# A change to a kernel

A Trainium2 kernel in raw Bass. Each change is traced through the code before it is run; then its result is given, and at the end why.

## The inputs

From the reference program:

~~~python
kernel_name = 'mk_hybrid_d2_jaxref_r8_9fb59e'
~~~

The reference program's inputs, by name, type and shape:

~~~text
L0_attn_a_x: float32 [8, 512, 128]
L0_attn_a_Wq: float32 [128, 128]
L0_attn_a_bq: float32 [128]
L0_attn_a_Wk: float32 [128, 128]
L0_attn_a_bk: float32 [128]
L0_attn_a_Wv: float32 [128, 128]
L0_attn_a_bv: float32 [128]
L0_attn_b_Wq: float32 [128, 128]
L0_attn_b_bq: float32 [128]
L0_attn_b_Wk: float32 [128, 128]
L0_attn_b_bk: float32 [128]
L0_attn_b_Wv: float32 [128, 128]
L0_attn_b_bv: float32 [128]
L0_attn_b_Wo: float32 [128, 128]
L0_attn_b_bo: float32 [128]
L0_attn_b_rel_table: float32 [255, 8]
L0_ffn_fast_b: float32 [16, 16]
L0_ffn_w_fc: float32 [512, 128]
L0_ffn_w_proj: float32 [128, 512]
L0_ffn_u: float32 [512, 16]
L0_ffn_v: float32 [16, 128]
L0_ffn_gate: float32 []
L1_attn_a_Wq: float32 [64, 64]
L1_attn_a_Wk: float32 [64, 64]
L1_attn_a_Wv: float32 [64, 64]
L1_attn_a_Wo: float32 [128, 64]
L1_attn_a_bo: float32 [128]
L1_attn_b_w_in: float32 [384, 128]
L1_attn_b_b_in: float32 [384]
L1_attn_b_w_out: float32 [128, 128]
L1_attn_b_b_out: float32 [128]
L1_ffn_W_base: float32 [128, 128]
L1_ffn_b_base: float32 [128]
L1_ffn_W_enc: float32 [8, 128, 32]
L1_ffn_b_enc: float32 [8, 32]
L1_ffn_W_dec: float32 [8, 32, 128]
L1_ffn_b_dec: float32 [8, 128]
L1_ffn_W_down: float32 [8, 128, 64]
L1_ffn_b_down: float32 [8, 64]
L1_ffn_W_up: float32 [8, 64, 128]
L1_ffn_b_up: float32 [8, 128]
L1_ffn_connected_idx: int32 [8]
~~~

## The kernel

This version passes the check below. Parts that the changes do not touch are left out, as marked.

~~~python
from contextlib import ExitStack
import concourse.bass as bass
from concourse import mybir
ALU = mybir.AluOpType
ACT = mybir.ActivationFunctionType
AX = mybir.AxisListType
F32 = mybir.dt.float32
BF16 = mybir.dt.bfloat16
I32 = mybir.dt.int32
P = 128
B, T, E = 8, 512, 128
NT = T // P
H = 16
HG, HPG = 4, 4
HT = T // 2
QU = 4
NU = HG * 2 * QU
COLS = HPG * HT // QU
POS, FULL, WINDOW = 0, 1, 2
DHEAD = (8, 4, 8)
A_UNITS = (((0, 0, 1), (1, 1, 2)), ((2, 0, 3),), ((3, 0, 4),))
RING = 3
HID = 512
FT = HID // P
RANK = 16
NA, AH, AR = 8, 32, 64
MAXLEN = 128
NREL = 2 * MAXLEN - 1
IB = 64
TAPS = 4
DELTAS = (192, 128, 64, 0, -64, -128)
RTL = 512
RWC = DELTAS[0] + TAPS - 1 + P + MAXLEN
ROWS = 64
SLOTS_Q = (0, 1, 2, 0, 1, 0)
SLOTS_K = (0, 0, 0, 1, 1, 2)
VC = 16
PREP_AT = 0
NEG = -1e30
EPS = 1e-5
PACK = AR + E + 1
PREP_SECTIONS = (
# ... lines 43 to 45 left out
SECTIONS = (
# ... lines 47 to 53 left out
OFF = {}
WCOLS = 0
# ... lines 56 to 58 left out
PREP_COLS = 0
# ... lines 60 to 62 left out
MISC = frozenset(("turnx", "a_v", "a_q", "a_k", "a_out", "proj_v", "proj_q", "proj_k", "spread", "weigh", "renorm", "unturn",
                  "outproj", "hidden", "ffn_out", "enc", "dec", "total", "down", "up"))
LAGS = {"norm_a": 1, "norm_b": 1, "norm_c": 1, "newton": 0.5, "normalise": 0.5, "turnx": 3, "rest": 0, "ffn_out": 4, "down": 3}
DVE_LINKS = {"norm_a": NT, "norm_b": NT, "norm_c": 4, "newton": 3, "rest": 1, "a_out": 1, "renorm": 1, "bias": 1, "pick": 1, "select": 1}
POOL_LINKS = {"rest": 1}
class Event:
    def __init__(self, kind, args, counts):
        self.kind, self.args, self.c = kind, args, counts
def banks_of(u):
    return 2 if u[0] == "mha" and u[1] != WINDOW else 1
class Section:
    def __init__(self, base, trips=1):
        self.base, self.trips, self.c, self.events, self.marks = dict(base), trips, {}, [], {}
        self.filled = []
    def add(self, kind, *args):
        c = self.c
        if kind == "shift":
            c["banks"] = c.get("banks", 0) + banks_of(args)
        for k, n in ((kind, 1), ("misc", int(kind in MISC)), ("dve", DVE_LINKS.get(kind, 0)),
                     ("pool", POOL_LINKS.get(kind, 0))):
            if n:
                c[k] = c.get(k, 0) + n
        self.events.append(Event(kind, args, dict(c)))
    def after(self):
        return {k: self.base.get(k, 0) + self.trips * self.c.get(k, 0) for k in set(self.base) | set(self.c)}
def norm_events(x):
    return [("norm_a", x), ("norm_b",), ("norm_c",)] + [("newton", i) for i in range(3)] + [("normalise", x)]
def head_events(b):
    ffn = [*norm_events("xa"), ("turnx", "xnT")]
    ffn += [("hidden", t) for t in range(FT)] + [("ffn_out", "xa")]
    norm = [*norm_events("xa"), ("turnx", "xnT0")]
    first = [("load", b), *norm_events("xin"), ("turnx", "xnT"),
             ("a_v",), ("a_q",), ("a_k",)]
    return first, ffn + norm + proj_events(POS) + [("repeat", 0), ("spread", 0, 0), ("spread", 0, 1)]
def proj_events(a):
    return [("proj_q", a), ("proj_k", a), ("rest", a), ("proj_v", a), ("middle", a), ("low", a)]
def out_events(a, src, dst):
    return [("bias", a, src, dst), ("unturn", a), ("outproj", a, dst)]
def routed_events(x):
    ev = [*norm_events(x), ("turnx", "xnT")]
    ev += [("enc", 0), ("enc", 1)] + [("dec", n) for n in range(NA)] + [("total",)]
    ev += [("pick", n) for n in range(1, 9)] + [("select", n) for n in range(NA - 1)] + [("selected",), ("down",), ("up", x)]
    return ev
def mid1_events():
    ev = out_events(POS, "xa", "xb") + [*norm_events("xb"), ("turnx", "xnT")]
    ev += [("hidden", t) for t in range(FT)] + [("ffn_out", "xb")]
    return ev + [*norm_events("xb"), ("turnx", "xnT")] + proj_events(FULL)
def mid2_events():
    ev = out_events(FULL, "xb", "xc") + routed_events("xc")
    return ev + [*norm_events("xc"), ("turnx", "xnT")] + proj_events(WINDOW)
def tail_events(b):
    return out_events(WINDOW, "xc", "xout"), routed_events("xout") + [("store", b)]
def lag(e):
    if e == ("norm_a", "xin"):
        return 6
    return LAGS.get(e[0], 3 if e[0] in MISC else 0.3)
def pipeline(sec, units, light):
    steps = len(units) + 4 if units else 0
    due = {}
    for lo, hi, events in light:
        total, at, slot = sum(lag(e) for e in events[1:]), 0, 0
        for m, e in enumerate(events):
            at += lag(e) if m else 0
            slot = max(slot, int(3 * lo + 3 * (hi - lo) * at / max(total, 1)))
            if e[0] not in MISC:
                slot += (2 - slot) % 3
            due.setdefault(slot, []).append(e)
    last = max([steps - 1] + [k // 3 for k in due])
    marks = sec.marks
    for k in range(last + 1):
        if k < len(units):
            u = units[k]
            need = 0
            if u[0] == "a":
                need = marks["a_k"]
            elif u[1] == POS and u[2] % QU == 0:
                need = marks["spread", u[2] // QU]
            m = len(sec.filled)
            sec.filled.append(((sec.filled[-1][0] if m else 0) + banks_of(u), banks_of(u)))
            if m >= RING:
                before = sec.filled[m - RING]
            else:
                before = (m + 1 - RING, 1) if sec.base else None
            sec.add("scores", *u, before, need)
        for e in due.get(3 * k, []):
            add_light(sec, e)
        if 0 <= k - 2 < len(units):
            sec.add("shift", *units[k - 2])
            marks[units[k - 2]] = sec.c["banks"]
        heavy = []
        if 0 <= k - 3 < len(units) and units[k - 3][0] == "mha":
            _, a, u = units[k - 3]
            if u % QU == QU - 1:
                heavy.append(("weigh", a, u // QU, marks[units[k - 3]]))
        if 0 <= k - 4 < len(units) and units[k - 4][0] == "mha":
            _, a, u = units[k - 4]
            if u % (2 * QU) == 2 * QU - 1:
                heavy.append(("renorm", a, u // (2 * QU)))
        if k < len(units) and units[k][0] == "mha" and units[k][1] == POS:
            u = units[k][2]
            nxt = u // QU + 1
            if nxt < 2 * HG and u % QU in (0, 1):
                heavy.append(("spread", nxt, u % QU))
                if u % QU == 1 and nxt % 2 == 1 and nxt + 1 < 2 * HG:
                    heavy.append(("repeat", nxt // 2 + 1))
        for e in due.get(3 * k + 1, []):
            add_light(sec, e)
        if 0 <= k - 1 < len(units):
            sec.add("turn", *units[k - 1])
        for e in heavy + due.get(3 * k + 2, []):
            add_light(sec, e)
def add_light(sec, e):
    if e[0] == "norm_a":
        e = e + (sec.marks.get("x", 0),)
    if e[0] == "a_out":
        e = e + (sec.marks[("a", next(i for i, segs in enumerate(A_UNITS) for s in segs if s[0] == e[1]))],)
    if e[0] == "store":
        e = e + (sec.marks["x"],)
    if e[0] in ("rest", "pick"):
        e = e + (sec.marks["proj_k" if e[0] == "rest" else "total"],)
    sec.add(*e)
    if e[0] in ("a_out", "outproj", "ffn_out", "up"):
        sec.marks["x"] = sec.c["misc"]
    if e[0] in ("a_k", "proj_k", "total"):
        sec.marks[e[0]] = sec.c["misc"]
    if e[0] == "spread":
        sec.marks["spread", e[1]] = sec.c["misc"]
def plan():
    mha = [[("mha", a, u) for u in range(NU)] for a in range(3)]
    single = [("a", i) for i in range(len(A_UNITS))]
    outs = [("a_out", t) for t in range(NT)]
    def iteration(sec, tail, head, nxt):
        light = []
        units = list(mha[FULL])
        if head is not None:
            first, rest = head_events(head)
            units = units[:8] + single + units[8:]
            light += [(0, 7, first), (11, 13, outs), (14, len(units) - 2, rest)]
        full_done = len(units) + 4
        if nxt:
            units += mha[POS] + mha[WINDOW]
            pos_done = len(units) - NU + 4
            mid2_to = pos_done - 6
        else:
            mid2_to = full_done + 30
        if tail is not None:
            outs_, rest = tail_events(tail)
            light.append((full_done - 2, full_done, outs_))
        light.append((full_done + 1, mid2_to, mid2_events()))
        if nxt:
            mid1_to = pos_done + 16 if tail is not None else len(units)
            light.append((pos_done, mid1_to, mid1_events()))
            if tail is not None:
                light.append((mid1_to + 1, len(units) + 2, rest))
        pipeline(sec, units, light)
        if not nxt:
            pipeline(sec, mha[WINDOW], [(0, 20, rest)])
    sections = []
    sec = Section({})
    first, rest = head_events(0)
    for e in first:
        add_light(sec, e)
    pipeline(sec, single, [(5, 6, outs), (7, 8, rest)])
    pipeline(sec, mha[POS], [])
    for e in mid1_events():
        add_light(sec, e)
    iteration(sec, None, 1, True)
    sections.append(sec)
    sec = Section(sec.after(), trips=B - 2)
    iteration(sec, 0, 2, True)
    sections.append(sec)
    sec = Section(sec.after())
    iteration(sec, B - 2, None, False)
    for part in tail_events(B - 1):
        for e in part:
            add_light(sec, e)
    sections.append(sec)
    return sections
def build(nc: bass.Bass, x: bass.AP, packed: bass.AP, cidx: bass.AP, out: bass.AP):
    relpad = nc.dram_tensor("relpad_scratch", (8, RTL), F32, kind="Internal").ap()
    sections = plan()
    with ExitStack() as ctx:
        def sb(name, shape, dt=F32):
            return ctx.enter_context(nc.sbuf_tensor(name, shape, dt))
        def sem(name):
            return ctx.enter_context(nc.semaphore(name))
        W = sb("W", [P, WCOLS])
        PT = sb("PT", [P, 2, NT * HPG * HT])
        PREP = PT[:, :, :].rearrange("p u n -> p (u n)")[:, 0:PREP_COLS]
        TERN = PT[:, :, :].rearrange("p u n -> p (u n)")[:, PREP_COLS:PREP_COLS + 5 * HID].rearrange(
            "p (n i) -> p n i", n=5)
        relrow = PT[:, :, :].rearrange("p u n -> p (u n)")[0:8, PREP_COLS + 5 * HID:PREP_COLS + 5 * HID + RTL]
        def w(name, rows=P):
            o, n = OFF[name]
            return W[0:rows, o:o + n] if o < WCOLS else PREP[0:rows, o - WCOLS:o - WCOLS + n]
# ... lines 258 to 273 left out
        X = {n: sb(n, [P, NT, E]) for n in ("xin", "xa", "xb", "xc", "xout")}
# ... lines 275 to 283 left out
        QF = sb("QF", [P, T])
        KF = sb("KF", [P, T])
        Q3 = sb("Q3", [P, 3, T], BF16)
        K3 = sb("K3", [P, 3, T], BF16)
        VA = sb("VA", [P, NT, E + 2])
        QOs = [sb(f"QO{i}", [P, H, T], BF16) for i in range(2)]
        KOs = [sb(f"KO{i}", [P, H, T], BF16) for i in range(2)]
        VO = [sb(f"VO{a}", [P, NT, H, VC]) for a in range(3)]
        WR = sb("WR", [P, HPG, 16, 8])
        QH = sb("QH", [P, 2, HPG, HT])
        MX = sb("MX", [P, RING, COLS], BF16)
        NM = sb("NM", [P, RING, 2])
        DG = sb("DG", [P, RING, 2, P], BF16)
        OS = sb("OS", [P, T])
        rec = sb("rec", [P, NT, HPG])
        AN = [sb(f"AN{a}", [P, NT, E]) for a in range(3)]
        ATT = sb("ATT", [E, T])
        Qrest, Krest = ATT, xn[:, :, :].rearrange("p t e -> p (t e)")
        arec = sb("arec", [P, 1])
        HB = sb("HB", [P, FT, T])
        EH, DF = HB[:, 0:2, :], HB[:, 2:4, :]
        PTA = HB[:, 0:len(A_UNITS), :]
        sq = sb("sq", [P, T], BF16)
        MID = sb("MID", [P, T])
        SEL = sb("SEL", [P, 2, PACK])
        LP = sb("LP", [P, NA])
        ch = sb("ch", [P, 8, NA])
        SB = ctx.enter_context(nc.psum_tensor("SB", [P, RING, 1024], F32))
        TB = ctx.enter_context(nc.psum_tensor("TB", [P, 1024], BF16))
        MB = ctx.enter_context(nc.psum_tensor("MB", [P, 512], F32))
# ... lines 314 to 325 left out
        misc_filled = sem("misc_filled")
        misc_read = sem("misc_read")
# ... lines 328 to 341 left out
        adapter_ready = sem("adapter_ready")
        class Walk:
            def __init__(self, sec, trip):
                self.sec, self.trip = sec, trip
            def n(self, ev, kind, back=0, times=1, before=0):
                return self.upto(ev.c.get(kind, 0) - back, kind, times, before)
            def upto(self, local, kind, times=1, before=0):
                v = (self.sec.base.get(kind, 0) + local) * times + before
                if self.trip is None:
                    return v
                assert v > 0, kind
                return self.trip * (self.sec.c[kind] * times) + v
            def ring(self, ev, kind, size):
                assert self.trip is None or self.sec.c[kind] % size == 0, (kind, self.sec.c[kind])
                return (self.sec.base.get(kind, 0) + ev.c[kind] - 1) % size
            def batch(self, b):
                return b if self.trip is None else self.trip + b
        def walk(eng, handlers):
            for sec in sections:
                if sec.trips == 1:
                    go = Walk(sec, None)
                    for ev in sec.events:
                        if ev.kind in handlers:
                            handlers[ev.kind](go, ev, *ev.args)
                else:
                    with eng.Fori(0, sec.trips) as trip:
                        go = Walk(sec, trip)
                        for ev in sec.events:
                            if ev.kind in handlers:
                                handlers[ev.kind](go, ev, *ev.args)
        def wait(eng, semaphore, value):
            if not isinstance(value, int) or value > 0:
                eng.wait_ge(semaphore, value)
        def unit(a, u):
            hg, hf, q = u // (2 * QU), u // QU % 2, u % QU
            if a == POS:
                h0, nh, i0, ni = HPG * hg, HPG, HT * hf + IB * q, IB
            elif a == FULL:
                h0, nh, i0, ni = HPG * hg + q, 1, HT * hf, HT
            else:
                h0, nh, i0, ni = HPG * hg + 2 * (q // 2), 2, HT * hf + P * (q % 2), P
            if a == WINDOW:
                t = i0 // P
                return h0, nh, i0, ni, {s: t - 1 + s for s in range(2) if t - 1 + s >= 0}
            return h0, nh, i0, ni, {s: s for s in range(NT)}
        def slot(r, nh=1):
            return SB[:, r, :].rearrange("p (t h i) -> p t h i", t=NT, h=nh)
        def pt(half):
            return PT[:, half % 2, :].rearrange("p (t h i) -> p t h i", t=NT, h=HPG)
        def operand(a, tensors):
            r0 = ROWS if a == FULL else 0
            return tensors[1 if a == WINDOW else 0], r0
        block = ctx.enter_context(nc.Block())
        @block.sync
        def _(sp):
# ... lines 397 to 407 left out
            sp.wait_ge(prep_pool, 2)
            for s, part in enumerate(SLOTS_K):
                sp.dma_start(relclip_c[8 * s:8 * s + 8, :], relparts[:, part, :]).then_inc(clip_loaded, 16)
            def rows_of(ap):
                return ap.rearrange("o (t p) e -> p (o t) e", p=P)
            def load(go, ev, b):
                wait(sp, misc_read, go.n(ev, "misc"))
                src = x[b:b + 1] if go.trip is None else x[bass.ds(go.batch(b), 1), :, :]
                sp.dma_start(X["xin"][:, :, :], rows_of(src)).then_inc(x_loaded, 16)
            def place(a, part, slots, tensors, src):
                dst, r0 = operand(a, tensors)
                d = DHEAD[a]
                for s in range(6):
                    if slots[s] == part:
                        r = r0 + d * s
                        sp.dma_start(dst[r:r + d, :, :], src[0:d * H, part, :]).then_inc(operands_in, 16)
            def proj_q(go, ev, a):
                wait(sp, misc_read, go.n(ev, "misc"))
                place(a, 0, SLOTS_Q, QOs, Q3)
            def proj_k(go, ev, a):
                wait(sp, misc_read, go.n(ev, "misc"))
                place(a, 0, SLOTS_K, KOs, K3)
            def middle(go, ev, a):
                wait(sp, q_parts, go.n(ev, "middle", times=2, before=-1))
                place(a, 1, SLOTS_Q, QOs, Q3)
                wait(sp, k_parts, go.n(ev, "middle", times=2, before=-1))
                place(a, 1, SLOTS_K, KOs, K3)
            def low(go, ev, a):
                wait(sp, q_parts, go.n(ev, "low", times=2))
                place(a, 2, SLOTS_Q, QOs, Q3)
                wait(sp, k_parts, go.n(ev, "low", times=2))
                place(a, 2, SLOTS_K, KOs, K3)
            def store(go, ev, b, mark):
                wait(sp, misc_read, go.upto(mark, "misc"))
                dst = out[b:b + 1] if go.trip is None else out[bass.ds(go.batch(b), 1), :, :]
                sp.dma_start(rows_of(dst), X["xout"][:, :, :]).then_inc(stored, 16)
            walk(sp, {"load": load, "proj_q": proj_q, "proj_k": proj_k, "middle": middle, "low": low, "store": store})
            sp.wait_ge(stored, 16 * B + 16)
        @block.gpsimd
        def _(pool):
# ... lines 448 to 477 left out
            pool.tensor_copy(relclip[:, :, :], relclip_c[:, :].unsqueeze(2).broadcast_to([ROWS, 2, P])
                             ).then_inc(prep_pool, 1)
            def rest(go, ev, a, mark):
                k = slice(0, DHEAD[a] * H)
                pool.wait_ge(misc_read, go.upto(mark, "misc"))
                pool.tensor_tensor(Krest[k, :], KF[k, :], K3[k, 0, :], ALU.subtract).then_inc(pool_step, 1)
            def middle(go, ev, a):
                k = slice(0, DHEAD[a] * H)
                pool.tensor_tensor(K3[k, 1, :], KF[k, :], K3[k, 0, :], ALU.subtract).then_inc(k_parts, 1)
            def low(go, ev, a):
                k = slice(0, DHEAD[a] * H)
                pool.wait_ge(pool_step, go.n(ev, "pool"))
                pool.wait_ge(k_parts, go.n(ev, "low", times=2, before=-1))
                pool.tensor_tensor(K3[k, 2, :], Krest[k, :], K3[k, 1, :], ALU.subtract).then_inc(k_parts, 1)
            def repeat(go, ev, hg):
                pool.wait_ge(misc_filled, go.n(ev, "misc"))
                pool.tensor_tensor(
                    WR[:, :, :, :],
                    w("wqn0")[:, 32 * hg:32 * hg + 32].rearrange("p (h d) -> p h d", h=HPG).unsqueeze(2)
                    .broadcast_to([P, HPG, 16, 8]),
                    ones_f[:, :].rearrange("p (a d) -> p a d", a=16).unsqueeze(1).broadcast_to([P, HPG, 16, 8]),
                    ALU.mult).then_inc(wq_repeated, 1)
            def hidden(go, ev, t):
                pool.wait_ge(misc_read, go.n(ev, "misc"))
                pool.tensor_tensor(HB[:, t, :], HB[:, t, :], HB[:, t, :], ALU.mult).then_inc(squared, 1)
            walk(pool, {"rest": rest, "middle": middle, "low": low, "repeat": repeat, "hidden": hidden})
        @block.tensor
        def _(pe):
# ... lines 506 to 521 left out
            def take(go, ev):
                wait(pe, misc_read, go.n(ev, "misc", back=1))
            def scores(go, ev, what, *args):
                r = go.ring(ev, "scores", RING)
                before = args[-2]
                if before:
                    pe.wait_ge(probs_ready, go.upto(before[0] + 1 - before[1], "banks"))
                if args[-1]:
                    wait(pe, misc_read, go.upto(args[-1], "misc"))
                if what == "a":
                    first = True
                    for it, c0, n in A_UNITS[args[0]]:
                        for j in range(n):
                            pe.matmul(SB[:, r, P * (c0 + j):P * (c0 + j) + P], KF[:, P * j:P * j + P],
                                      QF[:, P * it:P * it + P], start=first, stop=False, skip_group_check=True)
                            first = False
                        c = P * (c0 + n - 1)
                        ins = pe.matmul(SB[:, r, c:c + P], ident_b[:, :], masks[:, 1, :], start=False, stop=False,
                                        skip_group_check=True)
                    ins.then_inc(scores_ready, 1)
# ... lines 542 to 544 left out
                if u == 0:
                    pe.wait_ge(operands_in, go.n(ev, "low", times=12 * 16))
                qo, r0 = operand(a, QOs)
                ko, _ = operand(a, KOs)
                sc = slot(r, nh)
                begun = set()
                for s, jt in tiles.items():
                    pe_bank = s * COLS // 512
                    if pe_bank == 1 and pe_bank not in begun and before and before[1] == 2:
                        pe.wait_ge(probs_ready, go.upto(before[0], "banks"))
                    for h in range(nh):
                        ins = pe.matmul(sc[:, s, h, :], ko[r0:r0 + ROWS, h0 + h, P * jt:P * jt + P],
                                        qo[r0:r0 + ROWS, h0 + h, i0:i0 + ni], start=pe_bank not in begun, stop=False,
                                        skip_group_check=True)
                        begun.add(pe_bank)
                    if a == POS:
                        dl = i0 - P * jt
                        if dl in DELTAS:
                            il = i0 % HT
                            for c in range(TAPS):
                                y = DELTAS[0] + TAPS - 1 - dl - c
                                ins = pe.matmul(sc[:, s, :, c:IB:TAPS], relwin[:, y:y + P],
                                                QH[:, u // QU % 2, :, il + c:il + IB:TAPS],
                                                start=False, stop=False, skip_group_check=True)
                        else:
                            ins = pe.matmul(sc[:, s, :, :], relclip[:, 0 if dl > 0 else 1, :],
                                            qo[0:ROWS, h0:h0 + nh, i0:i0 + ni],
                                            start=False, stop=False, skip_group_check=True)
                    if a == WINDOW:
                        ins = pe.matmul(sc[:, s, :, :], ident_b[:, :], masks[:, s:s + 1, :].broadcast_to([P, nh, P]),
                                        start=False, stop=False, skip_group_check=True)
                ins.then_inc(scores_ready, 1)
            def turn(go, ev, what, *args):
                r = go.ring(ev, "turn", RING)
                pe.wait_ge(colmax_ready, go.n(ev, "turn"))
                wait(pe, rowmax_ready, go.n(ev, "turn", back=1))
                for q in range(len(A_UNITS[args[0]]) if what == "a" else 2):
                    ins = pe.transpose(TB[:, P * q:P * q + P], MX[:, r, P * q:P * q + P], ident_b[:, :])
                ins.then_inc(colmax_turned, 1)
            def shift(go, ev, what, *args):
                r = go.ring(ev, "shift", RING)
                pe.wait_ge(shift_ready, go.n(ev, "shift"))
                if what == "a":
                    for n_, (it, c0, n) in enumerate(A_UNITS[args[0]]):
                        ins = pe.matmul(SB[:, r, P * c0:P * (c0 + n)], ones_b[:, :],
                                        DG[:, r, n_:n_ + 1, :].broadcast_to([P, n, P]), start=False, stop=True,
                                        skip_group_check=True)
                    ins.then_inc(scores_shifted, 1)
# ... lines 593 to 595 left out
                for s in range(tiles[0], tiles[-1] + 1, 2):
                    n = min(2, tiles[-1] + 1 - s)
                    pe.matmul(SB[:, r, COLS * s:COLS * (s + n)], ones_b[:, :], row.broadcast_to([P, n, COLS]),
                              start=False, stop=True, skip_group_check=True).then_inc(scores_shifted, 1)
            def a_v(go, ev):
                take(go, ev)
                for t in range(NT):
                    ins = pe.matmul(MB[:, P * t:P * t + P], xnT["xnT"][:, P * t:P * t + P], w("wv_a"), start=True, stop=True)
                ins.then_inc(misc_filled, 1)
            def a_q(go, ev):
                take(go, ev)
                pe.matmul(MB[:, :], w("wq_a"), xnT["xnT"][:, :], start=True, stop=True).then_inc(misc_filled, 1)
            def a_k(go, ev):
                take(go, ev)
                pe.matmul(MB[:, :], w("wk_a"), xnT["xnT"][:, :], start=True, stop=True).then_inc(misc_filled, 1)
            def a_out(go, ev, it, mark):
                take(go, ev)
                pe.wait_ge(probs_ready, go.upto(mark, "banks"))
                ui, c0, n = next((i, s[1], s[2]) for i, segs in enumerate(A_UNITS) for s in segs if s[0] == it)
                for j in range(n):
                    ins = pe.matmul(MB[:, 0:E + 2], PTA[:, ui, P * (c0 + j):P * (c0 + j) + P], VA[:, j, :],
                                    start=(j == 0), stop=(j == n - 1))
                ins.then_inc(misc_filled, 1)
            def source(a):
                return (xnT["xnT0"] if a == POS else xnT["xnT"]), (E if a != FULL else E // 2)
            def proj_q(go, ev, a):
                take(go, ev)
                src, ein = source(a)
                pe.matmul(MB[:, :], w(f"wq{a}", ein), src[0:ein, :], start=True, stop=True).then_inc(misc_filled, 1)
            def proj_k(go, ev, a):
                take(go, ev)
                src, ein = source(a)
                pe.matmul(MB[:, :], w(f"wk{a}", ein), src[0:ein, :], start=True, stop=True).then_inc(misc_filled, 1)
            def proj_v(go, ev, a):
                take(go, ev)
                src, ein = source(a)
                rows = DHEAD[a] * H
                for t in range(NT):
                    ins = pe.matmul(MB[:, rows * t:rows * t + rows], src[0:ein, P * t:P * t + P], w(f"wv{a}", ein),
                                    start=True, stop=True)
                ins.then_inc(misc_filled, 1)
            def spread(go, ev, half, pair):
                take(go, ev)
                pe.wait_ge(wq_repeated, go.n(ev, "repeat"))
                for n in range(2):
                    ins = pe.matmul(MB[:, HT * n:HT * n + HT], WR[:, 2 * pair + n, :, :].rearrange("p a d -> p (a d)"),
                                    xnT["xnT0"][:, HT * (half % 2):HT * (half % 2) + HT], start=True, stop=True)
                ins.then_inc(misc_filled, 1)
            def weigh(go, ev, a, half, mark):
                take(go, ev)
                pe.wait_ge(probs_ready, go.upto(mark, "banks"))
                pr, h0 = pt(half), HPG * (half // 2)
                if a == WINDOW:
                    parts = [(P * n, P, s, t - 1 + s, s == max(0, 1 - t), s == 1)
                             for n, t in enumerate((2 * (half % 2), 2 * (half % 2) + 1)) for s in range(max(0, 1 - t), 2)]
                else:
                    parts = [(0, HT, j, j, j == 0, j == NT - 1) for j in range(NT)]
# ... lines 653 to 656 left out
                ins.then_inc(misc_filled, 1)
            def renorm(go, ev, a, hg):
                take(go, ev)
                for t in range(NT):
                    ins = pe.transpose(MB[:, P * t:P * t + P], OS[:, P * t:P * t + P], idf)
                ins.then_inc(misc_filled, 1)
            def unturn(go, ev, a):
                take(go, ev)
                for t in range(NT):
                    ins = pe.transpose(MB[:, P * t:P * t + P], AN[a][:, t, :], idf)
                ins.then_inc(misc_filled, 1)
            def outproj(go, ev, a, dst):
                take(go, ev)
                for t in range(NT):
                    ins = pe.matmul(MB[:, E * t:E * t + E], ATT[:, P * t:P * t + P], w(f"wo{a}"), start=True, stop=True)
                ins.then_inc(misc_filled, 1)
            def turnx(go, ev, dst):
                take(go, ev)
                pe.wait_ge(normed, go.n(ev, "normalise"))
                for t in range(NT):
                    ins = pe.transpose(MB[:, P * t:P * t + P], xn[:, t, :], idf)
                ins.then_inc(misc_filled, 1)
            def hidden(go, ev, t):
                take(go, ev)
                pe.matmul(MB[:, :], Wfc[:, P * t:P * t + P], xnT["xnT"][:, :], start=True, stop=True
                          ).then_inc(misc_filled, 1)
            def ffn_out(go, ev, dst, *_):
                take(go, ev)
                pe.wait_ge(squared, go.n(ev, "hidden"))
                for t in range(NT):
                    for c in range(FT):
                        ins = pe.matmul(MB[:, E * t:E * t + E], HB[:, c, P * t:P * t + P], Wpr[:, c, :],
                                        start=(c == 0), stop=(c == FT - 1))
                ins.then_inc(misc_filled, 1)
            def enc(go, ev, c):
                take(go, ev)
                pe.matmul(MB[:, :], w("enc")[:, P * c:P * c + P], xnT["xnT"][:, :], start=True, stop=True
                          ).then_inc(misc_filled, 1)
            def dec(go, ev, n):
                take(go, ev)
                pe.matmul(MB[:, :], w("dec")[:, E * n:E * n + E], EH[:, n // 4, :], start=True, stop=True
                          ).then_inc(misc_filled, 1)
            def total(go, ev):
                take(go, ev)
                pe.wait_ge(loss_part, go.n(ev, "dec"))
                pe.matmul(MB[:, 0:NA], ones_f[:, :], LP[:, :], start=True, stop=True).then_inc(misc_filled, 1)
            def down(go, ev):
                take(go, ev)
                pe.wait_ge(adapter_ready, go.n(ev, "selected"))
                pe.matmul(MB[0:AR, :], SEL[:, (NA - 1) % 2, 0:AR], xnT["xnT"][:, :], start=True, stop=True
                          ).then_inc(misc_filled, 1)
            def up(go, ev, dst, *_):
                take(go, ev)
                for t in range(NT):
                    pe.matmul(MB[:, E * t:E * t + E], xnT["xnT"][:, P * t:P * t + P], w("w_base"), start=True, stop=False)
                    ins = pe.matmul(MB[:, E * t:E * t + E], MID[:, P * t:P * t + P], SEL[:, (NA - 1) % 2, AR:AR + E],
                                    start=False, stop=True)
                ins.then_inc(misc_filled, 1)
            walk(pe, {"scores": scores, "turn": turn, "shift": shift, "a_v": a_v, "a_q": a_q, "a_k": a_k, "a_out": a_out,
                      "proj_q": proj_q, "proj_k": proj_k, "proj_v": proj_v, "spread": spread, "weigh": weigh,
                      "renorm": renorm, "unturn": unturn, "outproj": outproj, "turnx": turnx, "hidden": hidden,
                      "ffn_out": ffn_out, "enc": enc, "dec": dec, "total": total, "down": down, "up": up})
        @block.scalar
        def _(act):
            act.wait_ge(w_loaded, 16 * 5)
            act.wait_ge(prep_pool, 3)
            def shift(go, ev, what, *args):
                r = go.ring(ev, "shift", RING)
                if what == "a":
                    act.wait_ge(scores_shifted, go.n(ev, "banks"))
                    cols = P * sum(n for _, _, n in A_UNITS[args[0]])
                    act.activation(PTA[:, args[0], 0:cols], SB[:, r, 0:cols], ACT.Exp, scale=float(E) ** -0.5
                                   ).then_inc(probs_ready, 1)
                    return
                a, u = args
                h0, nh, i0, ni, tiles = unit(a, u)
                lo, hi = min(tiles), max(tiles) + 1
                il, hl = i0 % HT, h0 % HPG
                banks = banks_of((what, a, u))
                parts = [(lo, hi)] if a != FULL else [(0, 2), (2, 4)]
                for n, (lo, hi) in enumerate(parts):
                    act.wait_ge(scores_shifted, go.n(ev, "banks", back=len(parts) - 1 - n))
                    act.activation(pt(u // QU)[:, lo:hi, hl:hl + nh, il:il + ni], slot(r, nh)[:, lo:hi, :, :], ACT.Exp,
                                   scale=8.0 ** -0.5).then_inc(probs_ready, banks // len(parts))
            def copy_out(go, ev, dst, src, func=ACT.Copy, **kw):
                act.wait_ge(misc_filled, go.n(ev, "misc"))
                act.activation(dst, src, func, **kw).then_inc(misc_read, 1)
            def a_q(go, ev):
                copy_out(go, ev, QF[:, :], MB[:, :], ACT.Identity, bias=w("bq_a"))
            def a_k(go, ev):
                copy_out(go, ev, KF[:, :], MB[:, :], ACT.Identity, bias=w("bk_a"))
            def both(go, ev, full, high, a, bias):
                rows = DHEAD[a] * H
                bias = w(bias) if a != FULL else zero_col[0:rows, :]
                act.wait_ge(misc_filled, go.n(ev, "misc"))
                act.activation(full[0:rows, :], MB[0:rows, :], ACT.Identity, bias=bias)
                act.activation(high[0:rows, 0, :], MB[0:rows, :], ACT.Identity, bias=bias).then_inc(misc_read, 1)
            def proj_q(go, ev, a):
                both(go, ev, QF, Q3, a, f"bq{a}")
            def proj_k(go, ev, a):
                both(go, ev, KF, K3, a, f"bk{a}")
            def weigh(go, ev, a, half, mark):
                copy_out(go, ev, OS[:, HT * (half % 2):HT * (half % 2) + HT], MB[:, 0:HT])
            def unturn(go, ev, a):
                copy_out(go, ev, ATT[:, :], MB[:, :])
            def turnx(go, ev, dst):
                copy_out(go, ev, xnT[dst][:, :], MB[:, :])
            def hidden(go, ev, t):
                copy_out(go, ev, HB[:, t, :], MB[:, :], ACT.Relu)
            def enc(go, ev, c):
                copy_out(go, ev, EH[:, c, :], MB[:, :], ACT.Relu, bias=w("b_enc")[:, c:c + 1])
            def dec(go, ev, n):
                act.wait_ge(misc_read, go.n(ev, "misc"))
                wait(act, loss_part, go.n(ev, "dec", back=1))
                act.activation(sq[:, :], DF[:, n % 2, :], ACT.Square, accum_out=LP[:, n:n + 1]).then_inc(loss_part, 1)
            def down(go, ev):
                copy_out(go, ev, MID[0:AR, :], MB[0:AR, :], ACT.Relu, bias=SEL[0:AR, (NA - 1) % 2, PACK - 1:PACK])
            walk(act, {"shift": shift, "a_q": a_q, "a_k": a_k, "proj_q": proj_q, "proj_k": proj_k, "weigh": weigh,
                       "unturn": unturn, "turnx": turnx, "hidden": hidden, "enc": enc, "dec": dec, "down": down})
        @block.vector
        def _(dve):
            dve.wait_ge(w_loaded, 16 * 5)
            steps = [0]
            def done(ins):
                steps[0] += 1
                ins.then_inc(prep_step, 1)
            def plink(ins):
                done(ins)
                dve.wait_ge(prep_step, steps[0])
            dve.tensor_copy(ident_b[:, :], w("ident"))
            done(dve.tensor_scalar(negident_b[:, :], w("ident"), -1.0, None, ALU.mult))
# ... lines 788 to 790 left out
            plink(dve.tensor_scalar(wrap[:, :], cidx_f[:, :], 0.0, float(NA), ALU.is_lt, ALU.mult))
            plink(dve.tensor_tensor(cidx_f[:, :], cidx_f[:, :], wrap[:, :], ALU.add))
            plink(dve.tensor_scalar(cidx_f[:, :], cidx_f[:, :], 0.0, float(NA - 1), ALU.max, ALU.min))
            def ternary(src, dst, blocks, width, at):
                mag = TERN[:, 3, :].rearrange("p (t i) -> p t i", t=blocks)
                low = TERN[:, 4, :].rearrange("p (t i) -> p t i", t=blocks)
# ... lines 797 to 822 left out
            dve.wait_ge(prep_pe, 4)
            dve.wait_ge(prep_step, steps[0])
            dve.scalar_tensor_tensor(out=Wfc[:, :], in0=SB[:, 2, 512:1024], scalar=w("gate"), in1=Wfc[:, :],
                                     op0=ALU.mult, op1=ALU.add).then_inc(prep_dve, 1)
            def step(ins):
                ins.then_inc(dve_step, 1)
            def settle(go, ev, back=0):
                wait(dve, dve_step, go.n(ev, "dve", back=back))
            def filled(go, ev):
                dve.wait_ge(misc_filled, go.n(ev, "misc"))
            def scores(go, ev, what, *args):
                r = go.ring(ev, "scores", RING)
                dve.wait_ge(scores_ready, go.n(ev, "scores"))
                if what == "a":
                    segs = [(P * i, SB[:, r, P * c0:P * (c0 + n)], n, P) for i, (_, c0, n) in enumerate(A_UNITS[args[0]])]
# ... lines 838 to 846 left out
                ins.then_inc(colmax_ready, 1)
            def turn(go, ev, what, *args):
                r = go.ring(ev, "turn", RING)
                q = len(A_UNITS[args[0]]) if what == "a" else 2
                dve.wait_ge(colmax_turned, go.n(ev, "turn"))
                dve.tensor_reduce(NM[:, r, 0:q], TB[:, 0:P * q].rearrange("p (q j) -> p q j", q=q), AX.X, ALU.max
                                  ).then_inc(rowmax_ready, 1)
                dve.wait_ge(rowmax_ready, go.n(ev, "turn"))
                for i in range(q):
                    ins = dve.tensor_scalar(DG[:, r, i, :], negident_b[:, :], NM[:, r, i:i + 1], None, ALU.mult)
                ins.then_inc(shift_ready, 1)
            def norm_a(go, ev, src, mark):
                if src == "xin":
                    dve.wait_ge(x_loaded, go.n(ev, "load", times=16))
                else:
                    dve.wait_ge(misc_read, go.upto(mark, "misc"))
                for t in range(NT):
                    step(dve.bn_stats(stats[:, t, :], X[src][:, t, :]))
            def norm_b(go, ev):
                settle(go, ev, NT)
                dve.tensor_copy(fence[:, :], w("ident")[:, 0:1])
                for t in range(NT):
                    step(dve.bn_aggr(mv[:, t, :], stats[:, t, :]))
            def norm_c(go, ev):
                settle(go, ev, 4)
                step(dve.tensor_scalar(nhvar[:, :], mv[:, :, 1], EPS, -0.5, ALU.add, ALU.mult))
                step(dve.tensor_scalar(var[:, :], mv[:, :, 1], EPS, None, ALU.add))
                settle(go, ev, 2)
                step(dve.tensor_scalar(rs[0][:, :].bitcast(I32), var[:, :].bitcast(I32), 1, None, ALU.logical_shift_right))
                settle(go, ev, 1)
                step(dve.tensor_scalar(rs[1][:, :].bitcast(I32), rs[0][:, :].bitcast(I32), -1.0, float(0x5F3759DF),
                                       ALU.mult, ALU.add))
            def newton(go, ev, it):
                old, new = rs[(it + 1) % 2], rs[it % 2]
                settle(go, ev, 3)
                step(dve.tensor_tensor(nt[0][:, :], old[:, :], old[:, :], ALU.mult))
                settle(go, ev, 2)
                step(dve.tensor_tensor(nt[1][:, :], nt[0][:, :], nhvar[:, :], ALU.mult))
                settle(go, ev, 1)
                step(dve.scalar_tensor_tensor(out=new[:, :], in0=nt[1][:, :], scalar=1.5, in1=old[:, :],
                                              op0=ALU.add, op1=ALU.mult))
            def normalise(go, ev, src):
                settle(go, ev)
                wait(dve, k_parts, go.n(ev, "low", times=2))
                for t in range(NT):
                    ins = dve.tensor_scalar(xn[:, t, :], X[src][:, t, :], mv[:, t, 0:1], rs[0][:, t:t + 1],
                                            ALU.subtract, ALU.mult)
                ins.then_inc(normed, 1)
            def rest(go, ev, a, mark):
                q = slice(0, DHEAD[a] * H)
                dve.wait_ge(misc_read, go.upto(mark, "misc"))
                step(dve.tensor_tensor(Qrest[q, :], QF[q, :], Q3[q, 0, :], ALU.subtract))
            def middle(go, ev, a):
                q = slice(0, DHEAD[a] * H)
                dve.tensor_tensor(Q3[q, 1, :], QF[q, :], Q3[q, 0, :], ALU.subtract).then_inc(q_parts, 1)
            def low(go, ev, a):
                q = slice(0, DHEAD[a] * H)
                settle(go, ev)
                dve.wait_ge(q_parts, go.n(ev, "low", times=2, before=-1))
                dve.tensor_tensor(Q3[q, 2, :], Qrest[q, :], Q3[q, 1, :], ALU.subtract).then_inc(q_parts, 1)
            def a_v(go, ev):
                filled(go, ev)
                dve.tensor_tensor(VA[:, :, 0:E], MB[:, :].rearrange("p (t e) -> p t e", t=NT),
                                  w("bv_a").unsqueeze(1).broadcast_to([P, NT, E]), ALU.add).then_inc(misc_read, 1)
            def a_out(go, ev, it, mark):
                filled(go, ev)
                step(dve.reciprocal(arec[:, :], MB[:, E:E + 1]))
                settle(go, ev)
                dve.scalar_tensor_tensor(out=X["xa"][:, it, :], in0=MB[:, 0:E], scalar=arec[:, :],
                                         in1=X["xin"][:, it, :], op0=ALU.mult, op1=ALU.add).then_inc(misc_read, 1)
            def proj_v(go, ev, a):
                filled(go, ev)
                d = DHEAD[a]
                src = MB[:, 0:NT * H * d].rearrange("p (t h d) -> p t h d", t=NT, h=H)
                if a == FULL:
                    ins = dve.tensor_copy(VO[a][:, :, :, 0:d], src)
                else:
                    bv = w(f"bv{a}").rearrange("p (h d) -> p h d", h=H).unsqueeze(1).broadcast_to([P, NT, H, d])
                    ins = dve.tensor_tensor(VO[a][:, :, :, 0:d], src, bv, ALU.add)
                ins.then_inc(misc_read, 1)
            def spread(go, ev, half, pair):
                filled(go, ev)
                for n in range(2):
                    h = HPG * (half // 2) + 2 * pair + n
                    ins = dve.scalar_tensor_tensor(out=QH[:, half % 2, 2 * pair + n, :].rearrange("p (k i) -> p k i", i=IB),
                                                   in0=MB[:, HT * n:HT * n + HT].rearrange("p (k i) -> p k i", i=IB),
                                                   scalar=w("bqr0")[:, h:h + 1],
                                                   in1=w("onehot").unsqueeze(1).broadcast_to([P, HT // IB, IB]),
                                                   op0=ALU.add, op1=ALU.mult)
                ins.then_inc(misc_read, 1)
            def renorm(go, ev, a, hg):
                filled(go, ev)
                d = DHEAD[a]
                src = MB[:, :].rearrange("p (t h c) -> p t h c", t=NT, h=HPG)
                step(dve.reciprocal(rec[:, :, :], src[:, :, :, 8]))
                settle(go, ev)
                dve.tensor_tensor(AN[a][:, :, HPG * d * hg:HPG * d * (hg + 1)].rearrange("p t (h d) -> p t h d", h=HPG),
                                  src[:, :, :, 0:d], rec[:, :, :].unsqueeze(3).broadcast_to([P, NT, HPG, d]), ALU.mult
                                  ).then_inc(misc_read, 1)
            def bias(go, ev, a, src, dst):
                if dst == "xout":
                    wait(dve, stored, go.n(ev, "store", times=16, before=16))
                step(dve.tensor_tensor(X[dst][:, :, :], X[src][:, :, :], w(f"bo{a}").unsqueeze(1).broadcast_to([P, NT, E]),
                                       ALU.add))
            def add(go, ev, dst):
                filled(go, ev)
                dve.tensor_tensor(X[dst][:, :, :], X[dst][:, :, :], MB[:, :].rearrange("p (t e) -> p t e", t=NT), ALU.add
                                  ).then_inc(misc_read, 1)
            def outproj(go, ev, a, dst):
                settle(go, ev)
                add(go, ev, dst)
            def ffn_out(go, ev, dst):
                add(go, ev, dst)
            def dec(go, ev, n):
                filled(go, ev)
                wait(dve, loss_part, go.n(ev, "dec", back=2))
                dve.scalar_tensor_tensor(out=DF[:, n % 2, :], in0=MB[:, :], scalar=w("b_dec")[:, n:n + 1],
                                         in1=xnT["xnT"][:, :], op0=ALU.add, op1=ALU.subtract).then_inc(misc_read, 1)
            loss, least, later, first_, hot, picked, cid, hot2 = (ch[:, i, :] for i in range(8))
            def total(go, ev):
                filled(go, ev)
                dve.tensor_copy(loss, MB[:, 0:NA]).then_inc(misc_read, 1)
            def pick(go, ev, n, mark):
                if n == 1:
                    dve.wait_ge(misc_read, go.upto(mark, "misc"))
                    step(dve.tensor_reduce(least[:, 0:1], loss, AX.X, ALU.min))
                    return
# ... lines 974 to 989 left out
            def select(go, ev, n):
                settle(go, ev, 1)
                if n == 0:
                    step(dve.tensor_scalar(SEL[:, 0, :], packs[:, 0, :], hot2[:, 0:1], None, ALU.mult))
                else:
                    step(dve.scalar_tensor_tensor(out=SEL[:, n % 2, :], in0=packs[:, n, :], scalar=hot2[:, n:n + 1],
                                                  in1=SEL[:, (n - 1) % 2, :], op0=ALU.mult, op1=ALU.add))
            def selected(go, ev):
                settle(go, ev)
                n = NA - 1
                dve.scalar_tensor_tensor(out=SEL[:, n % 2, :], in0=packs[:, n, :], scalar=hot2[:, n:n + 1],
                                         in1=SEL[:, (n - 1) % 2, :], op0=ALU.mult, op1=ALU.add).then_inc(adapter_ready, 1)
            def up(go, ev, dst):
                add(go, ev, dst)
            walk(dve, {"scores": scores, "turn": turn, "norm_a": norm_a, "norm_b": norm_b, "norm_c": norm_c,
# ... lines 1005 to 1008 left out
def layout(i):
# ... lines 1010 to 1047 left out
    s["bqr0"] = np.tile(heads[0][3].reshape(H, 8).T, (16, 1))
# ... lines 1049 to 1068 left out
def kernel(**inputs):
# ... lines 1070 to 1079 left out
    args = [nc.dram_tensor(n, a.shape, mybir.dt.from_np(a.dtype), kind="ExternalInput").ap() for n, a in arrays.items()]
    args.append(nc.dram_tensor("out_dram", (B, T, E), F32, kind="ExternalOutput").ap())
# ... lines 1082 to 1085 left out
~~~

## The check

Each version is built for the chip and then run in the instruction-level simulator with its race detector on. The run must end, and the outputs must be finite and agree with the reference within bounds. A version can fail by a data race, a semaphore race, a deadlock, NaN or inf, wrong values, a read of memory that it has not written, or a refusal by the build. The simulator fills memory that was never written with NaN and refuses most reads of bytes that still belong to an earlier tile.

## Change 1, to the kernel above

~~~diff
--- before.py
+++ after.py
@@ -116,39 +116,68 @@
     if e == ("norm_a", "xin"):
         return 6
     return LAGS.get(e[0], 3 if e[0] in MISC else 0.3)
+UNIT_TIME = {"scores": (2.6, 0.85, 0.3), "turn": (0.1, 0.1, 0.1), "shift": (0.43, 0.43, 0.21)}
+MISC_TIME = {"turnx": 0.43, "unturn": 0.43, "renorm": 0.43, "total": 0.1, "outproj": 0.85, "ffn_out": 1.7, "weigh": 1.7, "up": 1.4}
+READ_TIME = 0.9
+PATIENCE = 5
+class Gaps:
+    def __init__(self, sec, light):
+        self.sec, self.idle, self.queue = sec, READ_TIME, []
+        for lo, hi, events in light:
+            total, at = sum(lag(e) for e in events[1:]), 0
+            for m, e in enumerate(events):
+                at += lag(e) if m else 0
+                self.queue.append((3 * lo + 3 * (hi - lo) * at / max(total, 1), e))
+        self.ready = 0
+    def work(self, kind, u):
+        self.sec.add(kind, *u)
+        self.idle += UNIT_TIME[kind][u[1] if u[0] == "mha" else WINDOW]
+    def put(self, e):
+        add_light(self.sec, e)
+        if e[0] in MISC:
+            self.idle = 0
+    def need(self, mark):
+        while mark not in self.sec.marks:
+            self.put(self.queue.pop(0)[1])
+        return self.sec.marks[mark]
+    def fill(self, gap, hold=False):
+        while self.queue and self.queue[0][0] <= gap:
+            due, e = self.queue[0]
+            if e[0] in MISC:
+                if hold or self.idle < READ_TIME and gap - due < PATIENCE:
+                    return
+                if e[0] in ("turnx", "down") and gap < self.ready + 3:
+                    return
+            else:
+                if gap % 3 != 2:
+                    return
+                self.ready = gap
+            self.queue.pop(0)
+            self.put(e)
 def pipeline(sec, units, light):
     steps = len(units) + 4 if units else 0
-    due = {}
-    for lo, hi, events in light:
-        total, at, slot = sum(lag(e) for e in events[1:]), 0, 0
-        for m, e in enumerate(events):
-            at += lag(e) if m else 0
-            slot = max(slot, int(3 * lo + 3 * (hi - lo) * at / max(total, 1)))
-            if e[0] not in MISC:
-                slot += (2 - slot) % 3
-            due.setdefault(slot, []).append(e)
-    last = max([steps - 1] + [k // 3 for k in due])
+    gaps = Gaps(sec, light)
     marks = sec.marks
-    for k in range(last + 1):
+    k = -1
+    while k + 1 < steps or gaps.queue:
+        k += 1
         if k < len(units):
             u = units[k]
             need = 0
             if u[0] == "a":
-                need = marks["a_k"]
+                need = gaps.need("a_k")
             elif u[1] == POS and u[2] % QU == 0:
-                need = marks["spread", u[2] // QU]
+                need = gaps.need(("spread", u[2] // QU))
+            elif u[1:] == (WINDOW, 0):
+                gaps.need(("low", WINDOW))
             m = len(sec.filled)
             sec.filled.append(((sec.filled[-1][0] if m else 0) + banks_of(u), banks_of(u)))
             if m >= RING:
                 before = sec.filled[m - RING]
             else:
                 before = (m + 1 - RING, 1) if sec.base else None
-            sec.add("scores", *u, before, need)
-        for e in due.get(3 * k, []):
-            add_light(sec, e)
-        if 0 <= k - 2 < len(units):
-            sec.add("shift", *units[k - 2])
-            marks[units[k - 2]] = sec.c["banks"]
+            gaps.work("scores", (*u, before, need))
+        gaps.fill(3 * k)
         heavy = []
         if 0 <= k - 3 < len(units) and units[k - 3][0] == "mha":
             _, a, u = units[k - 3]
@@ -165,12 +194,15 @@
                 heavy.append(("spread", nxt, u % QU))
                 if u % QU == 1 and nxt % 2 == 1 and nxt + 1 < 2 * HG:
                     heavy.append(("repeat", nxt // 2 + 1))
-        for e in due.get(3 * k + 1, []):
-            add_light(sec, e)
+        if 0 <= k - 2 < len(units):
+            gaps.work("shift", units[k - 2])
+            marks[units[k - 2]] = sec.c["banks"]
+        gaps.fill(3 * k + 1, hold=bool(heavy))
         if 0 <= k - 1 < len(units):
-            sec.add("turn", *units[k - 1])
-        for e in heavy + due.get(3 * k + 2, []):
-            add_light(sec, e)
+            gaps.work("turn", units[k - 1])
+        for e in heavy:
+            gaps.put(e)
+        gaps.fill(3 * k + 2)
 def add_light(sec, e):
     if e[0] == "norm_a":
         e = e + (sec.marks.get("x", 0),)
@@ -187,12 +219,16 @@
         sec.marks[e[0]] = sec.c["misc"]
     if e[0] == "spread":
         sec.marks["spread", e[1]] = sec.c["misc"]
+    if e[0] == "low":
+        sec.marks["low", e[1]] = sec.c["low"]
 def plan():
     mha = [[("mha", a, u) for u in range(NU)] for a in range(3)]
     single = [("a", i) for i in range(len(A_UNITS))]
     outs = [("a_out", t) for t in range(NT)]
     def iteration(sec, tail, head, nxt):
         light = []
+        for mark in ["a_k", ("low", WINDOW)] + [("spread", half) for half in range(2 * HG)]:
+            sec.marks.pop(mark, None)
         units = list(mha[FULL])
         if head is not None:
             first, rest = head_events(head)
~~~

### Trace

1. Hunks in order.
 - Hunk 1 adds `UNIT_TIME`, `MISC_TIME` (unused), `READ_TIME`, `PATIENCE` and the class `Gaps`. In `pipeline` it replaces the `due` dictionary with one FIFO queue, and calls `need` before scores for `a_k`, the spreads and `low` of WINDOW.
 - Hunk 2 moves the `shift` event behind the building of `heavy`. Turn and heavies go through `gaps`, with `hold=bool(heavy)` at gap 3k+1.
 - Hunk 3 records `sec.marks["low", e[1]]`, and `iteration` pops the `a_k`, `low` and `spread` marks.
 No engine handler, buffer, shape or semaphore changes. Only the order of events in `sec.events` does.

2. Is any event lost, duplicated or never placed? `while k + 1 < steps or gaps.queue` runs until the queue is empty. A MISC event is forced once `gap - due >= PATIENCE`. A plain event goes in at `gap % 3 == 2`. `turnx` and `down` go in once `gap >= self.ready + 3`, and `ready` stays fixed while they head the queue. `hold` applies at one gap in three, so every event is placed. The counts per section are therefore as before: 99 units in the loop, 99 % 3 = 0, and the assertion in `ring` holds.

3. Do engines agree on one order? Each engine walks the same list, and counts come from `Event.c` at the moment of adding. A deadlock would need a wait on a later event. `scores` of unit k waits on the shift of unit k-3, added at step k-1. `turn` of unit k-1 follows its scores. `weigh` reads `marks[units[k - 3]]`, set one step earlier, so moving the shift after the building of `heavy` does not matter. `take` uses `back=1`. Nothing points forward.

4. Does the FIFO keep the order of the light lists? In the loop: first (0..7), outs (11..13), rest (14..33), tail outs (37..39), mid2 (40..65), mid1 (71..87), tail rest (88..101). The intervals are disjoint and appended in rising order, so the queue never needs sorting. Within a list the order is kept, so `X`, `HB`, `xn`, `xnT`, `SEL` and `MB` users keep their sequence.

5. `need(("spread", 0))` stops at the first spread of half 0. Could `spread(0,1)` still be queued at POS unit 0 (k=35, gap 105)? Then scores would use QH heads 2 and 3 without a wait. The rest list has a lag sum of 46.9 over 57 gaps. Dues: turnx 79.7, proj_q 83.3, proj_k 87.0, proj_v 90.6, middle/low/repeat 91.0 to 91.7, spread(0,0) 95.35, spread(0,1) 99.
 - turnx goes in at gap 80: weigh at k=25 cleared idle, and 0.85 + 0.43 + 0.1 has accrued since.
 - proj_q at 84; proj_k at 87.
 - Weigh is added at k=29, and `rest` at 89.
 - Renorm at k=30 resets idle; gap 93 has 0.85, gap 94 has 1.28, so proj_v goes in at 94.
 - middle, low and repeat go in at 95.
 - Gap 96 has 0.1 + 0.85 = 0.95, so spread(0,0) goes in.
 - Gap 99 has 1.38, so spread(0,1) goes in. Were rounding to put its due a hair above 99, weigh at k=33 clears idle, 102 shows 0.85, and 103 shows 1.28 and places it.
 Both land before 105, so the mark covers both, being overwritten by the second.

6. Later spreads: at u=0 and u=1 of a half, heavies add the next half's two spreads, and `need` at u=4 finds the mark from the second. The pops in `iteration` drop the stale marks of the first section's earlier POS pass. In that earlier pass, `pipeline(sec, single, ...)` drains its queue first.

7. Stale `("a", i)` marks are not popped. Could `a_out` meet an old one in section 0? `a_out` 0 is due at 33, and the shift of `("a", 0)` (index 8) is added at k=10. `a_out` 3 is due at 39, and the shift of `("a", 2)` at k=12. `need("a_k")` at k=8 pulls only to the end of `first`, which precedes the outs. The marks are fresh.

8. Q3 and K3: ACT in `both` does not wait on the placing DMAs. The order comes through PE: `if u == 0: pe.wait_ge(operands_in, ...)` must precede the next proj_q in the list. POS low falls by 95, POS u0 at k=35, and WINDOW projections come after k=40. WINDOW low precedes k=67, since the new `need` would pull it if it were still queued, and FULL projections come after k=71. FULL low is drained by the section or trip end, FULL u0 is k=0 of the next, and POS projections come after 42. The Trainium skill's TensorE page states that MATMULs start and complete in program order, so the chain through `misc_filled` carries.

9. ATT doubles as Qrest: does an `unturn` overwrite it before `low` reads it? Tail `unturn` is due after 111, past POS u0 at 105; mid1 `unturn` comes after 213, past WINDOW u0 at 201. Both are covered by the `operands_in` wait, since the DMA waits on `q_parts`. Krest in `xn` is guarded by `wait(dve, k_parts, ...)` in `normalise`.

10. AN and VO: the last FULL renorm is heavy at k=39, placed before `fill(119)`, while mid2 starts at 120. The last POS renorm is at k=70 and mid1 starts at 213. A pull at k=67 would reach only mid2's low. VO[WINDOW] is written in mid2 before k=67, after the prior WINDOW weighs; VO[FULL] after 213, past FULL's last weigh at k=38.

11. HB: PTA is written by shifts at k=10..12 and read by `a_out` before `hidden` in the same FIFO. EH and DF of the tail's routed part are drained before the next trip. ACT ran the last `Square` on DF, and PE's `total` waits for it through `loss_part`; PE's dec matmuls and `total` precede PE's shift matmuls, whose `scores_shifted` ACT waits for. This closes.

12. Last section: the first pipeline drains mid2, so `("low", WINDOW)` exists when the second pipeline asks, and its pop came at the start of `iteration`. `store` takes `marks["x"]` after `up`. The queue is never popped empty.

13. DVE chains: `settle` counts every earlier link in the list, so heavies landing between norm events only strengthen the waits. `norm_a` takes the latest `x` mark, at or after its producer. MB stays serialised by `take` and `misc_read`, one user at a time.

14. Left out in part: `scores` for mha, `weigh`, `pick`; they use marks already traced. No fault was found. The riskiest place is QH read at POS unit 0 after `need(("spread", 0))`; the idle and patience rule places both spreads by gap 103, and `wait(pe, misc_read, go.upto(args[-1], "misc"))` orders the read. The forecast is a pass, with remaining doubt on orderings carried by unprinted lines.

Verdict before the run: it passes the check (chance of passing: 85 in 100).

### Result

The version passed the check.

## Why change 1 passed

A near version failed with a data race:

~~~text
RaceCondition: Single-core race (core 0)
WRITE(QF) without proper synchronization with prior op READ(QF) which is PE instruction #1397, but this WRITE is only synchronized with PE instructions through #1394.
Prior Instruction I-2238 :  PE Matmult wait:S[misc_read]>=4 out=[dt.float32@SB_set+1024:[[3072, 128], [1, 128]]] in=[dt.float32@QF_set:[[512, 128], [1, 128]], dt.float32@KF_set:[[512, 128], [1, 128]]] start_tensor_calc=True stop_tensor_calc=False tile_size=(128, 128) tile_position=(0, 0) 
[cut]
~~~

From that version to this one:

~~~diff
--- before.py
+++ after.py
@@ -228,4 +228,6 @@
     def iteration(sec, tail, head, nxt):
         light = []
+        for mark in ["a_k", ("low", WINDOW)] + [("spread", half) for half in range(2 * HG)]:
+            sec.marks.pop(mark, None)
         units = list(mha[FULL])
         if head is not None:
~~~

The weakest place is `need = gaps.need("a_k")` for the second batch's first `("a", 0)` unit, at k=8 (gap 24) of the first section's `iteration`. There `a_q` is due at 18.14; gap 19 is held for a weigh, which clears `idle`, so `a_q` goes in at gap 22. `a_k`, due at 21, has 0.1 of idle at gap 23 and is still queued at 24. `need` pulls it only if `"a_k"` is not in `marks`.

The first batch left that mark at 4 (turnx, a_v, a_q, a_k). `sec.marks.pop(mark, None)` removes it, so `a_k` is added before the scores and PE waits for its `misc_read`, which also follows ACT's write of QF.

Without the pop, PE waited only for the old value. The message shows `wait:S[misc_read]>=4`. Its output is ring slot 1, and scores 3 + 32 + 8 = 43 gives 43 % 3 = 1; QF at offset 0 is `it` = 0. The unsynchronised write is likely the second batch's `a_q` on ACT, which waits for PE's `a_q` matmul (#1394); two transposes of `turn` then lead to #1397. The deciding rule is from the code (`need` trusts any mark present) and the message (a read and a write that nothing orders).

On a chip. No chip run of this version is shown, and a pass in the simulator leaves that open.

The trace in hindsight. The forecast was right, but the deciding place was barely touched. Step 6 says the pops drop the stale marks of the "earlier POS pass" and never names `a_k`; step 7 assumes that `need("a_k")` pulls, without placing `a_k` by gaps. Step 5's gap run for spread recounts correctly.

Step 10 is false: "the last FULL renorm is heavy at k=39" and "FULL's last weigh at k=38". FULL u=31 is unit 34, so renorm is at k=38 and weigh at k=37; its conclusion stands.

Step 14 picked QH as riskiest; both of its spreads precede gap 105 anyway. Left-out `scores` lines were assumed to use traced marks. The pass settles the doubts left on unprinted lines for the simulator only.

To carry over. When a scheduler change makes a lookup such as `need` decide whether to emit an event, check that marks from an earlier pass over the same section cannot satisfy it, and place the event by hand at the first reuse.
